# A change to a kernel

A Trainium2 kernel in raw Bass. Each change is traced through the code before it is run; then its result is given, and at the end why.

## The inputs

From the reference program:

~~~python
kernel_name = 'mk_gnn_preln_d2_gnn_r32_9a9099'
~~~

The reference program's inputs, by name, type and shape:

~~~text
x: float32 [50000, 128]
src: int32 [100000]
dst: int32 [100000]
edge_attr_64: float32 [1650000, 64]
L0_gnn_Wl1: float32 [128, 128]
L0_gnn_bl1: float32 [128]
L0_gnn_Wr1: float32 [128, 128]
L0_gnn_Wlh: float32 [2, 128, 128]
L0_gnn_blh: float32 [2, 128]
L0_gnn_Wrh: float32 [2, 128, 128]
L1_gnn_W: float32 [128, 128]
L1_gnn_att_src: float32 [128]
L1_gnn_att_dst: float32 [128]
L1_gnn_bias: float32 [128]
L1_gnn_We: float32 [64, 128]
L1_gnn_be: float32 [128]
~~~

## The kernel

This version passes the check below. Parts that the changes do not touch are left out, as marked.

~~~python
import concourse.bass as bass
from concourse import mybir
from contextlib import ExitStack
F32 = mybir.dt.float32
BF16 = mybir.dt.bfloat16
I32 = mybir.dt.int32
ALU = mybir.AluOpType
ACT = mybir.ActivationFunctionType
AX = mybir.AxisListType
P = 128
N = 50000
E = 100000
D = 128
TILE = 2 * P
NG = -(-N // TILE)
NPAD = NG * TILE
TAIL = N - (NG - 1) * TILE
BEYOND = 1 << 20
NW = 3
SG = 4
NSG = NG // SG
SW = 2 * SG + 1
NWIN = NSG * SW
CH = 5
RUN = CH * P
BAND = [0, 0, 1, 1, 1]
HALF = NG // 2
UNROLL = 12
WRING = UNROLL // SG * SW
MRING = SW
RING = 4
DEEP = 12
GRING = UNROLL // SG
NRING = 6
NT = -(-N // P)
NE = -(-E // P)
TAIL_T = N - (NT - 1) * P
NAT_P, NAT = 125, 800
CW = 132
FAR = float(1 << 18)
NOWHERE = -1000.0
BIG = 2.0 ** 126
CUT = 2.0 ** 100
LAYERS = 3
EP = (E // (RUN + 1) + 2) * (RUN + 1)
class Step:
# ... lines 47 to 56 left out
        self.there = i is not None or 0 <= off < NG
# ... lines 58 to 63 left out
    def at(self, d):
        return Step(self.i, self.off + d)
    def uses(self, ring):
        return self.off // ring if self.i is None else (UNROLL // ring) * self.i + self.off // ring
def steps(eng, late, body):
    for t in range(NG + late):
        body(Step(None, t))
def ahead(s, d):
    return [s.at(k) for k in range(d + 1)] if s.i is None and s.t == 0 else [s.at(d)]
def in_phase(q):
    return NG // DEEP + (q < NG % DEEP)
def gathered(q):
    return NW if q % SG == 0 else NW - 1
def columns(n):
    return (P, P + P) if n == 0 else (0, P) if n == SW - 1 else (0, TILE)
def wait(eng, sem, value):
    if not isinstance(value, int) or value > 0:
        eng.wait_ge(sem, value)
class Count:
    def __init__(self, sem):
        self.sem, self.base, self.per, self.i, self.n = sem, 0, 0, 0, 0
    def begin(self, per, i):
        self.per, self.i, self.n = per, i, 0
    def inc(self, instruction, by=1):
        instruction.then_inc(self.sem, by)
        self.n += by
    def now(self):
        return self.at(self.n)
    def at(self, n):
        return self.i * self.per + (self.base + n)
    def end(self, steps):
        assert self.n == self.per, (self.n, self.per)
        self.base += self.per * steps
def build(nc, x, src, dst, wl1, bl1, wr1, wlh, blh, wrh, w_gat, att_s, att_d, bias, out):
    ctx = ExitStack()
    with ctx:
        def sb(name, shape, dt=F32):
            return ctx.enter_context(nc.sbuf_tensor(name, shape, dt))
        def sem(name):
            return ctx.enter_context(nc.semaphore(name))
        tab = [nc.dram_tensor(f"tab{i}", [2 * NPAD, D], F32).ap() for i in range(2)]
        gen_h = nc.dram_tensor("gen_h", [NT * P, CW], F32).ap()
        gen_s = nc.dram_tensor("gen_s", [NT * P, CW], F32).ap()
        edges = [nc.dram_tensor(f"edges{i}", [EP], I32).ap() for i in range(2)]
        tab_c = nc.dram_tensor("tab_c", [NPAD, CW], F32).ap()
        x1_d = nc.dram_tensor("x1_d", [NPAD, D], F32).ap()
# ... lines 110 to 142 left out
        w_valid = [cmp_m[0:HALF, 0:RUN], cmp_n[0:HALF, 0:RUN]]
        w_int = sb("w_int", [HALF, 2, RUN], I32)
        qty = sb("qty", [HALF, 4, RUN])
        extra = sb("extra", [HALF, 1])
# ... lines 147 to 149 left out
        zero4 = sb("zero4", [HALF, 4])
        odd_i = sb("odd_i", [HALF, 1], I32)
        even = sb("even", [HALF, 1])
        carry = sb("carry", [HALF, 1])
        shift_m = sb("shift_m", [HALF, HALF])
        off_h = sb("off_h", [HALF, 2, 2])
        step_h = sb("step_h", [HALF, 2])
        stat = sb("stat", [P, 8])
        stat_sb = sb("stat_sb", [1, 8])
        flag_f = sb("flag_f", [1, 8])
        flag = sb("flag", [1, 1], I32)
        place = sb("place", [P, NG, CH])
        vals = sb("vals", [P, NG, CH, 4], BF16)
        cmask = sb("cmask", [P, 2, CH, TILE], BF16)
        placed = sb("placed", [P, NWIN, 4])
        idx = sb("idx", [P, NWIN], I32)
        dcol = sb("dcol", [P, NWIN])
        empty = sb("empty", [P, NWIN])
        ibuf = sb("ibuf", [P, GRING, SW], I32)
        rows = sb("rows", [P, WRING, CW])
        sage = sb("sage", [P, 26 * D * 2])
        own = sage[:, 0:2048].rearrange("p (r j d) -> p r j d", r=RING, j=2)
        xin = sb("xin", [P, RING, 2, D])
        mask = sb("mask", [P, MRING, TILE])
        gu = sage[:, 2048:4096].rearrange("p (r j d) -> p r j d", r=RING, j=2)
        h = sage[:, 4096:4608].rearrange("p (b d) -> p b d", b=2)
        h_t = sage[:, 4608:5120].rearrange("p (b d) -> p b d", b=2)
        act = sage[:, 5120:5376].rearrange("p (j d) -> p j d", j=2)
        zed = sage[:, 5376:5632].rearrange("p (j d) -> p j d", j=2)
        x1 = sage[:, 5632:6144].rearrange("p (b j d) -> p b j d", b=2, j=2)
        x1b = sage[:, 6144:6656].rearrange("p (b j d) -> p b j d", b=2, j=2)
        early = gu[0:HALF, :, :, :].rearrange("p r j d -> p (r j d)")
        w_hi = early[:, 0:RUN]
        w_d = early[:, RUN:3 * RUN].rearrange("p (q e) -> p q e", q=2)
        cnt = sb("cnt", [P, 2])
        inv = sb("inv", [P, NG, 2])
        bst = sb("bst", [P, 2, 6])
# ... lines 187 to 189 left out
        nmr = sb("nmr", [P, 2, 2])
        own_c = sb("own_c", [P, DEEP, 2, CW])
        cut = sb("cut", [P, WRING, TILE], BF16)
        prob = sage[:, 0:2304].rearrange("p (w n) -> p w n", w=SW)
        node_of = sage[:, 2304:3840].bitcast(BF16).rearrange("p (r e) -> p r e", r=NRING)
        x1c = sage[:, 3840:5376].rearrange("p (r j d) -> p r j d", r=NRING, j=2)
# ... lines 196 to 226 left out
        g1 = sb("g1", [P, 8])
        w_idx = sb("w_idx", [P, 1], I32)
        g_x = sb("g_x", [P, D])
        g_x1 = sb("g_x1", [P, D])
        g_x1b = sb("g_x1b", [P, D])
        g_h = sb("g_h", [P, D])
        g_t = sb("g_t", [P, 2 * P])
        g_st = sb("g_st", [P, 6])
        g_mv = sb("g_mv", [P, 2])
        g_out = sb("g_out", [P, D])
        bank = [ctx.enter_context(nc.psum_tensor(f"bank{i}", [P, 512], F32)) for i in range(8)]
        ps_agg = [bank[0], bank[1]]
        ps_t = [bank[2], bank[3]]
        ps_g = [bank[4], bank[5]]
        ps_u = [bank[6], bank[7]]
        ps_place = [bank[0], bank[1], bank[0]]
        ps_z = [bank[0], bank[1]]
        ps_e = bank[2]
        ps_o = bank[4:8]
        def pair(bk, w=D, stride=D):
            return bk[:, 0:2 * stride].rearrange("p (j w) -> p j w", j=2)[:, :, 0:w]
        names = ("const_g const_v prep_v prep_p prep_ld nat_ld nxt_ld wt_ld row_ld run_ld "
                 "wt_ps wt_cp first_ps idx_g cm_done pl_ps pl_cp prep_end "
                 "x_ld0 x_ld1 x_ld2 x_ld3 own_ld0 own_ld1 own_ld2 own_ld3 ibuf_cp mask_done agg_done cnt_v inv_v "
                 "z_v h_v ln_v ln_a rs_v nmr_v h_a tr_done ht_cp dense_done g_cp u_cp st0 st1 st2 "
                 "st3 x1_v x1b_v stx0 stx1 "
                 "one_v turn cl0 cl1 cl2 cl3 cl4 cl5 cl6 cl7 cl8 cl9 cl10 cl11 cx0 cx1 cx2 cx3 cx4 cx5 cut_v sc_a zm_done "
                 "mx_v mt_a ad_a fs_v pf_a br_done hs_v pr_a t1_v "
                 "pv_done res_v cd_v bn_v out0 out1 zrow flag_v flag_ps wg_cp flag_rdy "
                 "ge_ld0 ge_rows0 ge_st0 ge_ld1 ge_rows1 ge_st1 ge_ld2 ge_rows2 ge_st2 ge_ld3 ge_rows3 ge_st3 "
                 "gn_ld0 gn_st0 gn_ld1 gn_st1 gn_ld2 gn_st2 gn_ld3 gn_st3 gn_ld4 gn_st4 ge_v ge_a ge_m gn_v gn_a "
                 "gn_m low_g edge_st prep_seq turn_v turn_s chain_v chain_ps shift_g").split()
        S = {n: sem(n) for n in names}
        row_ld = [sem(f"row_ld{q}") for q in range(DEEP)]
        def rows_there(eng, g, ph):
            eng.wait_ge(row_ld[g.q], 16 * gathered(g.q) * ((ph - 1) * in_phase(g.q) + g.uses(DEEP) + 1))
        block = ctx.enter_context(nc.Block())
        def tab_rows(t, p):
            return tab[p][bass.ds(t * (2 * TILE), 2 * TILE), :].rearrange("(j p r) d -> p j (r d)", j=2, r=2)
        def node_rows(a, t):
            return a[bass.ds(t * TILE, TILE), :].rearrange("(j p) d -> p j d", j=2)
        def sync_program(eng):
            wt = S["wt_ld"]
# ... lines 270 to 297 left out
        def fast_sync(eng):
            def load_x(s):
                ld = S[f"x_ld{s.r}"]
                if s.last:
                    eng.dma_start(xin[0:TAIL, s.r, 0, :], x[N - TAIL:N, :]).then_inc(ld, 16)
                else:
                    eng.dma_start(xin[:, s.r, :, :], node_rows(x, s.t)).then_inc(ld, 16)
            def store(o, ph):
                eng.wait_ge(S["g_cp"], ph * NG + o.t + 1)
                eng.wait_ge(S["u_cp"], ph * NG + o.t + 1)
                eng.dma_start(tab_rows(o.t, ph % 2), gu[:, o.r, :, :]).then_inc(S[f"st{o.r}"], 16)
            def phase0(s):
                for g in ahead(s, 2):
                    if g.there:
                        wait(eng, S["h_a"], g.t - RING + 1)
                        load_x(g)
                if s.at(-5).there:
                    store(s.at(-5), 0)
# ... lines 316 to 321 left out
                def load(g):
                    wait(eng, S["h_v"], ka + g.t - RING + 1)
                    eng.dma_start(own[:, g.r, :, :], tab_rows(g.t, (ph - 1) % 2)).then_inc(S[f"own_ld{g.r}"], 16)
                    if ph == LAYERS:
                        wait(eng, S["x1_v"], g.t - RING + 1)
                        load_x(g)
                def phase(s):
                    for g in ahead(s, 2):
                        if g.there:
                            load(g)
                    if ph < LAYERS and s.at(-3).there:
                        store(s.at(-3), ph)
                    if ph == LAYERS and s.at(-1).there:
                        o = s.at(-1)
                        eng.wait_ge(S["x1b_v"], o.t + 1)
                        eng.dma_start(node_rows(x1_d, o.t), x1b[:, o.b, :, :]).then_inc(S[f"stx{o.b}"], 16)
                    if ph == LAYERS and s.at(-5).there:
                        o = s.at(-5)
                        eng.wait_ge(S["g_cp"], ph * NG + o.t + 1)
                        eng.dma_start(node_rows(tab_c, o.t), gu[:, o.r, :, 0:CW]).then_inc(S[f"st{o.r}"], 16)
# ... lines 342 to 349 left out
            def phase_c(s):
                for g in ahead(s, 4):
                    if g.there:
                        wait(eng, S["res_v"], g.t - DEEP + 1)
                        eng.dma_start(own_c[:, g.q, :, :], node_rows(tab_c, g.t)).then_inc(S[f"cl{g.q}"], 16)
                g = s.at(-3)
                if g.there:
                    wait(eng, S["res_v"], g.t - NRING + 1)
                    eng.dma_start(x1c[:, g.n, :, :], node_rows(x1_d, g.t)).then_inc(S[f"cx{g.n}"], 16)
                o = s.at(-8)
                if o.there:
                    eng.wait_ge(S["res_v"], o.t + 1)
                    if o.last:
                        eng.dma_start(out[N - TAIL:N, :], res[0:TAIL, o.b, 0, :]).then_inc(S[f"out{o.b}"], 16)
                    else:
                        eng.dma_start(node_rows(out, o.t), res[:, o.b, :, :]).then_inc(S[f"out{o.b}"], 16)
# ... lines 366 to 368 left out
        def gpsimd_program(eng):
# ... lines 370 to 396 left out
            for q in range(2):
                eng.indirect_dma_start(out=row_d[:, q, :], out_offset=None,
                                       in_=dst.rearrange("(p a) -> p a", a=NAT),
                                       in_offset=bass.IndirectOffsetOnAxis(ap=row_i[:, q:q + 1], axis=0)
                                       ).then_inc(S["row_ld"], 16)
            eng.wait_ge(S["prep_v"], 2)
            eng.wait_ge(S["edge_st"], 64)
            view = [a.rearrange("(p a) -> p a", a=RUN + 1) for a in edges]
            for q in range(2):
                for a, to in zip(view, (run_s, run_d)):
                    eng.indirect_dma_start(out=to[:, q, :], out_offset=None, in_=a,
                                           in_offset=bass.IndirectOffsetOnAxis(ap=start_i[:, q:q + 1], axis=1)
                                           ).then_inc(S["run_ld"], 16)
            eng.wait_ge(S["flag_rdy"], 1)
            ok = eng.value_load(flag[0:1, 0:1], min_val=0, max_val=1)
            with eng.If(ok):
                fast_gpsimd(eng)
            with eng.Else():
                general_gpsimd(eng)
        def fast_gpsimd(eng):
            eng.wait_ge(S["zrow"], 2)
            for ph in range(1, LAYERS + 2):
                ka = (ph - 1) * NG
                for r in range(RING):
                    eng.wait_ge(S[f"st{r}"], 16 * (ph * NG // RING))
                table = tab[(ph - 1) % 2] if ph <= LAYERS else tab_c
                width = D if ph <= LAYERS else CW
                last = 2 * NPAD - 1 if ph <= LAYERS else NPAD - 1
                def gathers(s):
                    if not s.there:
                        return
                    eng.wait_ge(S["ibuf_cp"], (ph - 1) * NSG + s.uses(SG) + 1)
                    if ph <= LAYERS:
                        wait(eng, S["agg_done"], ka + s.t - DEEP + 2)
                    else:
                        wait(eng, S["pv_done"], s.t - DEEP + 2)
                    if s.i is not None:
                        eng.sem_inc(S["turn"], 1)
                    for w in s.new:
                        eng.indirect_dma_start(out=rows[:, s.win[w], 0:width], out_offset=None, in_=table,
                                               in_offset=bass.IndirectOffsetOnAxis(
                                                   ap=ibuf[:, s.g, 2 * s.k + w:2 * s.k + w + 1], axis=0),
                                               bounds_check=last, oob_is_err=False
                                               ).then_inc(row_ld[s.q], 16)
                if ph == LAYERS + 1:
                    eng.wait_ge(S["agg_done"], LAYERS * NG)
                steps(eng, 0, gathers)
        def scalar_program(eng):
            for n in range(7):
                eng.wait_ge(S["wt_ps"], n + 1)
                to = wcat[:, n // 2, (n % 2) * D:(n % 2 + 1) * D] if n < 6 else w_t[:, :]
                eng.activation(to, bank[n][:, 0:P], ACT.Copy).then_inc(S["wt_cp"], 1)
            eng.activation(wg[:, 0:D], w_raw[:, 6, :], ACT.Copy).then_inc(S["wt_cp"], 1)
            eng.wait_ge(S["wt_ps"], 8)
            eng.activation(wg[:, D:D + 2], bank[0][:, 0:2], ACT.Copy).then_inc(S["wg_cp"], 1)
            for q in range(2):
                for k in range(4):
                    n = 4 * q + k
                    eng.wait_ge(S["prep_p"], n + 1)
                    view = bank[n % 4 + 2][:, 0:CH * HALF].rearrange("p (c t) -> p t c", c=CH)
                    to = place[:, :, :].rearrange("p (t u) c -> p t u c", u=2)[:, :, q, :] if k == 0 else \
                        vals[:, :, :, k - 1].rearrange("p (t u) c -> p t u c", u=2)[:, :, q, :]
                    eng.activation(to, view, ACT.Copy).then_inc(S["pl_cp"], 1)
            eng.wait_ge(S["flag_rdy"], 1)
            ok = eng.value_load(flag[0:1, 0:1], min_val=0, max_val=1)
# ... lines 462 to 465 left out
        def fast_scalar(eng):
            def norm_scale(g, k):
                eng.wait_ge(S["ln_v"], k + 1)
                eng.activation(std[:, g.b, :], mv[:, g.b, :, 1], ACT.Sqrt, bias=eps[:, 0:1]).then_inc(S["ln_a"], 1)
            def norm(g, k, kb, tile, at):
                eng.wait_ge(S["nmr_v"], k + 1)
                wait(eng, S["tr_done"], kb + g.t - 1)
                for j in range(2):
                    a = eng.activation(h[:, g.b, j * D:(j + 1) * D], tile[:, at, j, :], ACT.Relu,
                                       bias=nmr[:, g.b, j:j + 1], scale=rstd[:, g.b, j:j + 1])
                a.then_inc(S["h_a"], 1)
            def ht_copy(g, kb):
                eng.wait_ge(S["tr_done"], kb + g.t + 1)
                wait(eng, S["dense_done"], kb + g.t - 1)
                eng.activation(h_t[:, g.b, :], ps_t[g.b][:, 0:2 * P], ACT.Copy).then_inc(S["ht_cp"], 1)
            def g_copy(g, kb, width=D):
                eng.wait_ge(S["dense_done"], kb + g.t + 1)
                wait(eng, S[f"st{g.r}"], 16 * (kb // RING + g.uses(RING)))
                eng.activation(gu[:, g.r, :, 0:width], pair(ps_g[g.b], width, TILE), ACT.Copy).then_inc(S["g_cp"], 1)
            def phase0(s):
                if s.at(-1).there:
                    norm_scale(s.at(-1), s.t - 1)
                if s.at(-2).there:
                    norm(s.at(-2), s.t - 2, 0, xin, s.at(-2).r)
                if s.at(-3).there:
                    ht_copy(s.at(-3), 0)
                if s.at(-4).there:
                    g_copy(s.at(-4), 0)
                o = s.at(-2)
                if o.there and o.k == SG - 1:
                    eng.wait_ge(S["pl_ps"], o.t + 1)
                    eng.activation(placed[:, bass.ds(o.w - 2 * o.k, SW), 0:3],
                                   ps_place[o.g][:, 0:SW * 4].rearrange("p (w v) -> p w v", v=4)[:, :, 0:3],
                                   ACT.Copy).then_inc(S["prep_end"], 1)
            steps(eng, 4, phase0)
            def idx_copy(g, ph):
                for n in range(SG):
                    f = g.at(n)
                    wait(eng, row_ld[f.q], 16 * gathered(f.q) * ((ph - 1) * in_phase(f.q) + f.uses(DEEP)))
                eng.activation(ibuf[:, g.g, :], idx[:, bass.ds(g.w, SW)], ACT.Copy,
                               scale=1.0 if ph <= LAYERS else 0.5).then_inc(S["ibuf_cp"], 1)
            eng.wait_ge(S["idx_g"], 1)
            for ph in range(1, LAYERS + 1):
                kb = ph * NG
                def phase(s):
                    if ph == LAYERS and s.at(-2).there:
                        norm(s.at(-2), NG + s.t - 2, kb, x1, s.b)
                    if ph == LAYERS and s.at(-3).there:
                        ht_copy(s.at(-3), kb)
                    o = s.at(-3 if ph < LAYERS else -5)
                    if o.there:
                        g_copy(o, kb, D if ph < LAYERS else D + 2)
                    for g in ahead(s, 8):
                        if g.there and g.k == 0:
                            idx_copy(g, ph)
                    if ph < LAYERS and s.at(-1).there:
                        ht_copy(s.at(-1), kb)
                    if ph == LAYERS and s.at(-1).there:
                        norm_scale(s.at(-1), NG + s.t - 1)
                steps(eng, 5 if ph == LAYERS else 3, phase)
            def phase_c(s):
                for g in ahead(s, 8):
                    if g.there and g.k == 0:
                        idx_copy(g, LAYERS + 1)
                if s.there:
                    eng.wait_ge(S["cut_v"], s.t + 1)
                    rows_there(eng, s, LAYERS + 1)
                    wait(eng, S["zm_done"], s.t - 2)
                    for w in s.new:
                        a, b = columns(2 * s.k + w)
                        m = eng.activation(score[:, 2 * s.k + w, a:b], cut[:, s.win[w], a:b], ACT.Identity,
                                           bias=rows[:, s.win[w], D:D + 1])
                    m.then_inc(S["sc_a"], 1)
                o = s.at(-1)
                if o.there:
                    eng.wait_ge(S["mx_v"], o.t + 1)
                    wait(eng, S["br_done"], o.uses(SG) - 1)
                    eng.activation(node_of[:, o.n, :], ps_z[o.b][:, :], ACT.Identity, scale=1.0 / CUT,
                                   bias=ones[:, 0:1]).then_inc(S["mt_a"], 1)
                    if s.k == 0:
                        eng.wait_ge(S["fs_v"], 10 * o.uses(SG) + 5)
                        eng.activation(pself[:, :], dself[:, :], ACT.Exp).then_inc(S["pf_a"], 1)
                o = s.at(-5)
                if o.there:
                    eng.wait_ge(S["hs_v"], 4 * o.uses(SG) + 4)
                    wait(eng, S["pv_done"], o.t - 2)
                    for w in o.new:
                        a, b = columns(2 * o.k + w)
                        m = eng.activation(prob[:, 2 * o.k + w, a:b], cut[:, o.win[w], a:b], ACT.Exp,
                                           bias=ed[:, o.g, 2 * o.k + w:2 * o.k + w + 1])
                    m.then_inc(S["pr_a"], 1)
# ... lines 557 to 589 left out
        def fast_tensor(eng):
            eng.wait_ge(S["pl_cp"], 8)
            def placing(s):
                eng.wait_ge(S["cm_done"], s.t + 1)
                if s.k == 0:
                    wait(eng, S["prep_end"], s.uses(SG) - (s.g > 0))
                to = ps_place[s.g]
                for w in range(NW):
# ... lines 598 to 606 left out
            def turn_h(g, kb, ready, n):
                eng.wait_ge(ready, n)
                wait(eng, S["ht_cp"], kb + g.t - 1)
                for j in range(2):
                    m = eng.transpose(ps_t[g.b][:, j * P:(j + 1) * P], h[:, g.b, j * D:(j + 1) * D], ident[:, :])
                m.then_inc(S["tr_done"], 1)
            def dense(g, kb, w_g, w_u, width):
                eng.wait_ge(S["ht_cp"], kb + g.t + 1)
                wait(eng, S["g_cp"], kb + g.t - 1)
                if w_u is not None:
                    wait(eng, S["u_cp"], kb + g.t - 1)
                for j in range(2):
                    m = eng.matmul(ps_g[g.b][:, j * TILE:j * TILE + width], h_t[:, g.b, j * P:(j + 1) * P], w_g,
                                   start=True, stop=True)
                    if w_u is not None:
                        m = eng.matmul(ps_u[g.b][:, j * TILE:j * TILE + D], h_t[:, g.b, j * P:(j + 1) * P], w_u,
                                       start=True, stop=True)
                m.then_inc(S["dense_done"], 1)
            def phase0(s):
                if s.at(-2).there:
                    turn_h(s.at(-2), 0, S["h_a"], s.t - 1)
                if s.at(-1).there:
                    placing(s.at(-1))
                if s.at(-3).there:
                    dense(s.at(-3), 0, wcat[:, 0, 0:D], wcat[:, 0, D:2 * D], D)
            steps(eng, 3, phase0)
            for ph in range(1, LAYERS + 1):
                kb = ph * NG
                ka = (ph - 1) * NG
                def phase(s):
                    if s.there:
                        eng.wait_ge(S["mask_done"], ka + s.t + 1)
                        wait(eng, S["z_v"], ka + s.t - 1)
                        rows_there(eng, s, ph)
                        for w, j, m0 in ((0, 0, 0), (1, 0, 1), (1, 1, 2), (2, 1, 3)):
                            c0 = P * (1 - m0 % 2)
                            eng.matmul(ps_agg[s.b][:, j * TILE:j * TILE + D + 1],
                                       mask[:, s.win[w] % MRING, c0:c0 + P], rows[:, s.win[w], 0:D + 1],
                                       start=(m0 % 2 == 0), stop=False)
                            if m0 == 1:
                                eng.wait_ge(S[f"own_ld{s.r}"], 16 * (ka // RING + s.uses(RING) + 1))
                            if m0 % 2:
                                m = eng.matmul(ps_agg[s.b][:, j * TILE:j * TILE + D], ident[:, :],
                                               own[:, s.r, j, 0:D], start=False, stop=True)
                        m.then_inc(S["agg_done"], 1)
                    if ph < LAYERS:
                        if s.at(-1).there:
                            turn_h(s.at(-1), kb, S["h_v"], ka + s.t)
                        if s.at(-2).there:
                            dense(s.at(-2), kb, wcat[:, ph, 0:D], wcat[:, ph, D:2 * D], D)
                    else:
                        if s.at(-3).there:
                            turn_h(s.at(-3), kb, S["h_a"], NG + s.t - 2)
                        if s.at(-4).there:
                            dense(s.at(-4), kb, wg[:, :], None, D + 2)
# ... lines 662 to 664 left out
            def phase_c(s):
                if s.there:
                    eng.wait_ge(S["sc_a"], s.t + 1)
                    wait(eng, S["mt_a"], s.t - 1)
                    for j in range(2):
                        for n in range(2):
                            m = eng.transpose(ps_z[s.b][:, j * TILE + n * P:j * TILE + (n + 1) * P],
                                              score[:, 2 * s.k + j + n, (1 - n) * P:(2 - n) * P], ident[:, :])
                    m.then_inc(S["zm_done"], 1)
                o = s.at(-6)
                if o.there:
                    eng.wait_ge(S["pr_a"], o.t + 1)
                    wait(eng, S["res_v"], o.t - SG + 1)
                    for j in range(2):
                        for n in range(2):
                            m = eng.matmul(ps_o[o.k][:, j * TILE:j * TILE + D + 3],
                                           prob[:, 2 * o.k + j + n, (1 - n) * P:(2 - n) * P],
                                           rows[:, o.win[j + n], 0:D + 3], start=(n == 0), stop=(n == 1))
                    m.then_inc(S["pv_done"], 1)
                o = s.at(-1)
                if o.there and s.k == 0:
                    eng.wait_ge(S["mt_a"], o.t + 1)
                    eng.wait_ge(S["fs_v"], 10 * o.uses(SG) + 10)
                    wait(eng, S["hs_v"], 4 * o.uses(SG))
                    for w in range(SW):
                        for h in (w - 1, w):
                            if 0 <= h < 2 * SG:
                                f = o.at(h // 2 - SG + 1)
                                at = (h % 2) * TILE + (w - h) * P
                                m = eng.matmul(ps_e[:, 6 * w:6 * w + 6], node_of[:, f.n, at:at + P],
                                               adm_b[:, h, :, :].rearrange("p v k -> p (v k)"),
                                               start=(h == max(w - 1, 0)), stop=(h == min(w, 2 * SG - 1)))
                    m.then_inc(S["br_done"], 1)
            steps(eng, 6, phase_c)
        def vector_program(eng):
# ... lines 700 to 706 left out
            def op(ins):
                seq[0] += 1
                ins.then_inc(S["prep_seq"], 1)
                eng.wait_ge(S["prep_seq"], seq[0])
# ... lines 711 to 740 left out
            eng.sem_inc(S["prep_v"], 1)
            eng.wait_ge(S["row_ld"], 32)
            for q in range(2):
                op(eng.tensor_scalar(cmp_n[0:HALF, :], row_d[:, q, :], thr[0:HALF, q:q + 1], None, ALU.is_lt))
# ... lines 745 to 823 left out
        def fast_vector(eng, op):
            eng.wait_ge(S["pl_cp"], 8)
            def place_mask(s):
                wait(eng, S["pl_ps"], s.t - 1)
                for c in range(CH):
                    m = eng.tensor_scalar(cmask[:, s.b, c, :], iota_c[:, BAND[c] * P:BAND[c] * P + TILE],
                                          place[:, bass.ds(s.t, 1), c:c + 1].rearrange("p t c -> p (t c)"),
                                          None, ALU.is_equal)
                m.then_inc(S["cm_done"], 1)
            def stats(g, k, tile, at):
                wait(eng, S["ln_v"], k)
                for j in range(2):
                    m = eng.bn_stats(bst[:, j, :], tile[:, at, j, :])
                m.then_inc(S["bn_v"], 1)
            def stats_end(g, k):
                eng.wait_ge(S["bn_v"], k + 1)
                if g.i is not None:
                    eng.sem_inc(S["turn_v"], 1)
                for j in range(2):
                    m = eng.bn_aggr(mv[:, g.b, j, :], bst[:, j, :])
                m.then_inc(S["ln_v"], 1)
            def scale(g, k):
                eng.wait_ge(S["ln_a"], k + 1)
                wait(eng, S["h_a"], k - 1)
                eng.reciprocal(rstd[:, g.b, :], std[:, g.b, :]).then_inc(S["rs_v"], 1)
            def shift(g, k):
                eng.wait_ge(S["rs_v"], k + 1)
                eng.scalar_tensor_tensor(nmr[:, g.b, :], mv[:, g.b, :, 0], -1.0, rstd[:, g.b, :], ALU.mult,
                                         ALU.mult).then_inc(S["nmr_v"], 1)
            def u_copy(g, kb, layer):
                eng.wait_ge(S["dense_done"], kb + g.t + 1)
                wait(eng, S[f"st{g.r}"], 16 * (kb // RING + g.uses(RING)))
                eng.tensor_tensor(gu[:, g.r, :, D:2 * D], pair(ps_u[g.b], D, TILE),
                                  b_bc[:, layer, :].unsqueeze(1).to_broadcast([P, 2, D]), ALU.add
                                  ).then_inc(S["u_cp"], 1)
            def phase0(s):
                if s.there:
                    eng.wait_ge(S[f"x_ld{s.r}"], 16 * (s.uses(RING) + 1))
                    stats(s, s.t, xin, s.r)
                if s.at(-1).there:
                    scale(s.at(-1), s.t - 1)
                if s.at(-4).there:
                    u_copy(s.at(-4), 0, 0)
                if s.at(-1).there:
                    shift(s.at(-1), s.t - 1)
                if s.there:
                    place_mask(s)
                    stats_end(s, s.t)
            steps(eng, 4, phase0)
            eng.wait_ge(S["prep_end"], NSG)
            pv = placed[:, :, :]
            idx_f = idx[:, :]
            dc_f = dcol[:, :]
            op(eng.tensor_scalar(dc_f, pv[:, :, 2], -1.0, None, ALU.add))
            op(eng.tensor_scalar(empty[:, :], dc_f, 0.0, FAR, ALU.is_lt, ALU.mult))
            op(eng.scalar_tensor_tensor(empty[:, :], pv[:, :, 1], 2.0, empty[:, :], ALU.mult, ALU.add))
            op(eng.scalar_tensor_tensor(idx_f, pv[:, :, 0], 512.0, empty[:, :], ALU.mult, ALU.add))
            eng.sem_inc(S["idx_g"], 1)
            def masks(g, to, io, done, w, value):
                if w not in g.new:
                    return
                a, b = columns(2 * g.k + w)
                node = dcol[:, bass.ds(g.w + w, 1)]
                if value is None:
                    m = eng.tensor_scalar(to[:, g.win[w] % MRING, a:b], io[:, a:b], node, None, ALU.is_equal)
                else:
                    m = eng.tensor_scalar(to[:, g.win[w], a:b], io[:, a:b], node, value, ALU.not_equal, ALU.mult)
                if w == NW - 1:
                    m.then_inc(S[done], 1)
            for ph in range(1, LAYERS + 1):
                ka = (ph - 1) * NG
                kb = ph * NG
                if ph == LAYERS:
                    for r in range(RING):
                        eng.wait_ge(S[f"st{r}"], 16 * (ph * NG // RING))
                    eng.memset(gu[:, :, :, D + 2:CW], 1.0).then_inc(S["one_v"], 1)
                def phase(s):
                    def mask_part(w):
                        g = s.at(1)
                        if g.there:
                            if w == 0:
                                wait(eng, S["agg_done"], ka + g.t - 1)
                            masks(g, mask, iota, "mask_done", w, None)
                    if s.i is None and s.t == 0:
                        for w in range(NW):
# ... lines 909 to 912 left out
                    if s.there:
                        eng.wait_ge(S["agg_done"], k + 1)
                        acc_ps = pair(ps_agg[s.b], D + 1, TILE)
                        if ph == 1:
                            eng.tensor_scalar(cnt[:, :], acc_ps[:, :, D], 1.0, None, ALU.add).then_inc(S["cnt_v"], 1)
                    if s.there:
                        mask_part(0)
                        inv_t = inv[:, bass.ds(s.t, 1), :].rearrange("p t j -> p (t j)")
                        if ph == 1:
                            eng.wait_ge(S["cnt_v"], k + 1)
                            eng.reciprocal(inv_t, cnt[:, :]).then_inc(S["inv_v"], 1)
                        mask_part(1)
                        mask_part(2)
                        if ph == 1:
                            eng.wait_ge(S["inv_v"], k + 1)
                        wait(eng, S["h_v"], k)
                        for j in range(2):
# ... lines 930 to 946 left out
                    if ph == LAYERS:
                        if s.there:
                            eng.wait_ge(S["h_v"], k + 1)
                            eng.wait_ge(S[f"x_ld{s.r}"], 16 * (NG // RING + s.uses(RING) + 1))
                            wait(eng, S["h_a"], NG + s.t - 1)
                            eng.tensor_tensor(x1[:, s.b, :, :], act[:, :, :], xin[:, s.r, :, :], ALU.add
                                              ).then_inc(S["x1_v"], 1)
                        o = s.at(-1)
                        if o.there:
                            scale(o, NG + o.t)
                            wait(eng, S[f"stx{o.b}"], 16 * o.uses(2))
                            eng.tensor_tensor(x1b[:, o.b, :, :], x1[:, o.b, :, :],
                                              b_bc[:, LAYERS, :].unsqueeze(1).to_broadcast([P, 2, D]), ALU.add
# ... lines 960 to 962 left out
            def phase_c(s):
                def cut_part(g, w):
                    if g.there:
                        if w == 0:
                            wait(eng, S["pr_a"], g.t - DEEP + 2)
                        masks(g, cut, iota_b, "cut_v", w, -CUT)
                if s.i is None and s.t == 0:
# ... lines 970 to 974 left out
                if front:
                    for n in range(SG):
                        f = s.at(n - SG)
                        eng.wait_ge(S[f"cl{f.q}"], 16 * (f.uses(DEEP) + 1))
                    q0 = s.at(-SG).q
                    oc = own_c[:, q0:q0 + SG, :, :].rearrange("p r j c -> p (r j) c")
                    base = 10 * o.uses(SG)
                    fs = S["fs_v"]
                    wait(eng, S["br_done"], o.uses(SG))
                    eng.wait_ge(S["mx_v"], o.t + 1)
                    eng.tensor_tensor(top[:, :], mx[:, :], oc[:, :, D], ALU.max).then_inc(fs, 1)
                    wait(eng, S["pf_a"], o.uses(SG))
                    eng.tensor_tensor(zs[:, 1, :], oc[:, :, D], oc[:, :, D + 1], ALU.add)
                    eng.tensor_copy(adm[:, :, 0], oc[:, :, D + 1])
# ... lines 989 to 1006 left out
                if r.there:
                    eng.wait_ge(S["pv_done"], r.t + 1)
                    if r.k == 0:
                        eng.wait_ge(S["fs_v"], 10 * r.uses(SG) + 10)
                    eng.scalar_tensor_tensor(dsum[:, :], pair(ps_r, D + 3, TILE)[:, :, D + 2], 1e-16,
                                             pself_2[:, r.g, 2 * r.k:2 * r.k + 2], ALU.add, ALU.add
# ... lines 1013 to 1029 left out
                if front:
                    eng.wait_ge(fs, base + 8)
                    eng.tensor_tensor(adm_b[:, :, :, 2], adm_r[:, :, :], adm_b[:, :, :, 1], ALU.subtract
                                      ).then_inc(fs, 1)
                    eng.wait_ge(S["pf_a"], o.uses(SG) + 1)
                    eng.tensor_scalar(pself_2[:, o.g, :], pself[:, :], 2.0, None, ALU.mult).then_inc(fs, 1)
                b = s.at(-2)
# ... lines 1037 to 1039 left out
                if back:
                    at = 4 * b.uses(SG)
                    w0 = b.win[0] - 2 * b.k
                    eng.wait_ge(S["br_done"], b.uses(SG) + 1)
                    eng.tensor_reduce(edge_v[:, :, :].rearrange("p w v -> p (w v)"),
                                      pse.rearrange("p (a k) -> p a k", k=3), AX.X, ALU.add).then_inc(hs, 1)
# ... lines 1046 to 1049 left out
                if back:
                    eng.wait_ge(hs, at + 1)
                    eng.tensor_tensor(ez[:, :], rows[:, w0:w0 + SW, D], edge_v[:, :, 0], ALU.add).then_inc(hs, 1)
                if r.there:
                    eng.wait_ge(S["cd_v"], 2 * r.t + 2)
                    eng.wait_ge(S["t1_v"], r.t + 1)
                    eng.wait_ge(S[f"cx{r.n}"], 16 * (r.uses(NRING) + 1))
                    wait(eng, S[f"out{r.b}"], 16 * r.uses(2))
                    m = eng.scalar_tensor_tensor(res[:, r.b, 0, :], part_o[:, 0, :], rden[:, 0:1],
                                                 x1c[:, r.n, 0, :], ALU.mult, ALU.add)
# ... lines 1060 to 1066 left out
                if back:
                    eng.wait_ge(hs, at + 3)
                    wait(eng, S["pr_a"], b.t - DEEP + 1)
                    eng.tensor_tensor(ed[:, b.g, :], el[:, :], edge_v[:, :, 1], ALU.subtract).then_inc(hs, 1)
            steps(eng, 7, phase_c)
        NODE_V, NODE_M, NODE_A = (4, 5, 5, 12, 12), (0, 2, 2, 4, 0), (2, 1, 1, 4, 1)
        def tile_of(a, t, w=None):
            rows_ = a[bass.ds(t * P, P), :] if not isinstance(t, int) else a[t * P:(t + 1) * P, :]
            return rows_ if w is None else rows_[:, 0:w]
        def node_loop(eng, body):
            with eng.Fori(0, NT - 1) as t:
                body(t, P)
            body(NT - 1, TAIL_T)
# ... lines 1080 to 1117 left out
        def general_gpsimd(eng):
            stored = {0: 32, 1: 32, 2: 32, 3: 48}
            v_base = 0
            for ph in range(LAYERS + 1):
                ld, rw, st = Count(S[f"ge_ld{ph}"]), Count(S[f"ge_rows{ph}"]), Count(S[f"ge_st{ph}"])
                eng.wait_ge(S[f"gn_st{ph}"], stored[ph] * NT)
                table = gen_h if ph < LAYERS else tab_c[0:NT * P, :]
                k = 3 if ph == LAYERS else 2
                v_n = 7 + 1 if ph < LAYERS else 18
                with eng.Fori(0, NE) as i:
                    ld.begin(32, i)
                    rw.begin(16 * k, i)
                    st.begin(16, i)
                    for c in range(2):
                        ld.inc(eng.dma_start(se[:, c:c + 1],
                                             edges[c][bass.ds(i * P, P)].rearrange("(p a) -> p a", a=1)), 16)
                    eng.wait_ge(S[f"ge_ld{ph}"], ld.now())
                    eng.sem_inc(S["turn"], 1)
                    for to, frm, c in ((g_row, table, 0), (g_sum, gen_s, 1), (g_dst, table, 1))[:k]:
                        rw.inc(eng.indirect_dma_start(out=to[:, :], out_offset=None, in_=frm,
                                                      in_offset=bass.IndirectOffsetOnAxis(ap=se[:, c:c + 1], axis=0),
                                                      bounds_check=N - 1, oob_is_err=False), 16)
                    eng.wait_ge(S["ge_v"], i * v_n + (v_base + v_n))
                    eng.sem_inc(S["turn"], 1)
                    st.inc(eng.indirect_dma_start(out=gen_s,
                                                   out_offset=bass.IndirectOffsetOnAxis(ap=w_idx[:, :], axis=0),
                                                  in_=g_new[:, :], in_offset=None,
                                                  bounds_check=N - 1, oob_is_err=False), 16)
                    eng.wait_ge(S[f"ge_st{ph}"], st.now())
                    eng.sem_inc(S["turn"], 1)
                for c in (ld, rw, st):
                    c.end(NE)
                v_base += v_n * NE
        def general_scalar(eng):
            v_base = m_base = 0
            for ph in range(LAYERS + 2):
                vn = NODE_V[ph]
                mn = NODE_M[ph]
                if ph == LAYERS + 1:
                    with eng.Fori(0, NE) as i:
# ... lines 1158 to 1161 left out
                        eng.wait_ge(S["ge_m"], i * 4 + (2 * NE * LAYERS + 3))
                        eng.activation(wide[:, :], bank[2][:, 0:P], ACT.Copy).then_inc(S["ge_a"], 1)
                def body(t, n):
                    def a(ins):
                        ins.then_inc(S["gn_a"], 1)
                    def v_at(n):
                        eng.wait_ge(S["gn_v"], t * vn + (v_base + n))
                    def m_at(n):
                        eng.wait_ge(S["gn_m"], t * mn + (m_base + n))
# ... lines 1171 to 1240 left out
            def edge_ids(o, i, kb):
                eng.wait_ge(S[f"ge_ld{kb // NE}"], i * 32 + 32)
                o(eng.tensor_copy(df[:, :], se[:, 1:2]))
                o(eng.tensor_scalar(wide[:, :], ones[:, :], df[:, 0:1], None, ALU.mult))
            def first_of(o):
                o(eng.tensor_tensor(tmp[:, :], same[:, :], low[:, :], ALU.mult))
                o(eng.tensor_reduce(g1[:, 0:1], tmp[:, :], AX.X, ALU.max))
                o(eng.tensor_scalar(g1[:, 1:2], g1[:, 0:1], FAR, None, ALU.mult))
                o(eng.tensor_tensor(w_idx[:, :], g1[:, 1:2], df[:, :], ALU.add))
# ... lines 1250 to 1253 left out
                    def o(ins):
                        ev.inc(ins)
                        eng.wait_ge(S["ge_v"], ev.now())
# ... lines 1257 to 1268 left out
                    def o(ins):
                        ev.inc(ins)
                        eng.wait_ge(S["ge_v"], ev.now())
# ... lines 1272 to 1304 left out
                    def o(ins):
                        nv.inc(ins)
                        eng.wait_ge(S["gn_v"], nv.now())
                    def stats_of(tile):
                        o(eng.bn_stats(g_st[:, :], tile))
                        if n == P:
                            eng.sem_inc(S["turn_v"], 1)
                        o(eng.bn_aggr(g_mv[:, :], g_st[:, :]))
                    def scale_of(a_at):
                        eng.wait_ge(S["gn_a"], t * an + (a_base + a_at))
                        o(eng.reciprocal(g1[:, 1:2], g1[:, 0:1]))
                        o(eng.scalar_tensor_tensor(g1[:, 2:3], g_mv[:, 0:1], -1.0, g1[:, 1:2], ALU.mult, ALU.mult))
# ... lines 1317 to 1359 left out
_INS = ['x', 'src', 'dst', 'L0_gnn_Wl1', 'L0_gnn_bl1', 'L0_gnn_Wr1', 'L0_gnn_Wlh', 'L0_gnn_blh', 'L0_gnn_Wrh',
        'L1_gnn_W', 'L1_gnn_att_src', 'L1_gnn_att_dst', 'L1_gnn_bias']
def kernel(**inputs):
# ... lines 1363 to 1368 left out
    for name in _INS:
        a = _np.ascontiguousarray(inputs[name])
        arrays[f"in_{name}"] = a
        args.append(nc.dram_tensor(f"in_{name}", a.shape, _mybir.dt.from_np(a.dtype), kind="ExternalInput").ap())
    args.append(nc.dram_tensor("out_0", (N, D), _mybir.dt.float32, kind="ExternalOutput").ap())
# ... lines 1374 to 1376 left out
~~~

## The check

Each version is built for the chip and then run in the instruction-level simulator with its race detector on. The run must end, and the outputs must be finite and agree with the reference within bounds. A version can fail by a data race, a semaphore race, a deadlock, NaN or inf, wrong values, a read of memory that it has not written, or a refusal by the build. The simulator fills memory that was never written with NaN and refuses most reads of bytes that still belong to an earlier tile.

## Change 1, to the kernel above

~~~diff
--- before.py
+++ after.py
@@ -165,7 +165,8 @@
         idx = sb("idx", [P, NWIN], I32)
         dcol = sb("dcol", [P, NWIN])
         empty = sb("empty", [P, NWIN])
-        ibuf = sb("ibuf", [P, GRING, SW], I32)
+        empty_c = place[:, :, :].rearrange("p t c -> p (t c)")[:, 0:NWIN]
+        idx_c = sb("idx_c", [P, NWIN], I32)
         rows = sb("rows", [P, WRING, CW])
         sage = sb("sage", [P, 26 * D * 2])
         own = sage[:, 0:2048].rearrange("p (r j d) -> p r j d", r=RING, j=2)
@@ -247,7 +248,7 @@
             return bk[:, 0:2 * stride].rearrange("p (j w) -> p j w", j=2)[:, :, 0:w]
         names = ("const_g const_v prep_v prep_p prep_ld nat_ld nxt_ld wt_ld row_ld run_ld "
                  "wt_ps wt_cp first_ps idx_g cm_done pl_ps pl_cp prep_end "
-                 "x_ld0 x_ld1 x_ld2 x_ld3 own_ld0 own_ld1 own_ld2 own_ld3 ibuf_cp mask_done agg_done cnt_v inv_v "
+                 "x_ld0 x_ld1 x_ld2 x_ld3 own_ld0 own_ld1 own_ld2 own_ld3  mask_done agg_done cnt_v inv_v "
                  "z_v h_v ln_v ln_a rs_v nmr_v h_a tr_done ht_cp dense_done g_cp u_cp st0 st1 st2 "
                  "st3 x1_v x1b_v stx0 stx1 "
                  "one_v turn cl0 cl1 cl2 cl3 cl4 cl5 cl6 cl7 cl8 cl9 cl10 cl11 cx0 cx1 cx2 cx3 cx4 cx5 cut_v sc_a zm_done "
@@ -415,17 +416,18 @@
                 general_gpsimd(eng)
         def fast_gpsimd(eng):
             eng.wait_ge(S["zrow"], 2)
+            eng.wait_ge(S["idx_g"], 1)
             for ph in range(1, LAYERS + 2):
                 ka = (ph - 1) * NG
                 for r in range(RING):
                     eng.wait_ge(S[f"st{r}"], 16 * (ph * NG // RING))
                 table = tab[(ph - 1) % 2] if ph <= LAYERS else tab_c
+                source = idx if ph <= LAYERS else idx_c
                 width = D if ph <= LAYERS else CW
                 last = 2 * NPAD - 1 if ph <= LAYERS else NPAD - 1
                 def gathers(s):
                     if not s.there:
                         return
-                    eng.wait_ge(S["ibuf_cp"], (ph - 1) * NSG + s.uses(SG) + 1)
                     if ph <= LAYERS:
                         wait(eng, S["agg_done"], ka + s.t - DEEP + 2)
                     else:
@@ -435,7 +437,7 @@
                     for w in s.new:
                         eng.indirect_dma_start(out=rows[:, s.win[w], 0:width], out_offset=None, in_=table,
                                                in_offset=bass.IndirectOffsetOnAxis(
-                                                   ap=ibuf[:, s.g, 2 * s.k + w:2 * s.k + w + 1], axis=0),
+                                                   ap=source[:, s.w + w:s.w + w + 1], axis=0),
                                                bounds_check=last, oob_is_err=False
                                                ).then_inc(row_ld[s.q], 16)
                 if ph == LAYERS + 1:
@@ -498,13 +500,6 @@
                                    ps_place[o.g][:, 0:SW * 4].rearrange("p (w v) -> p w v", v=4)[:, :, 0:3],
                                    ACT.Copy).then_inc(S["prep_end"], 1)
             steps(eng, 4, phase0)
-            def idx_copy(g, ph):
-                for n in range(SG):
-                    f = g.at(n)
-                    wait(eng, row_ld[f.q], 16 * gathered(f.q) * ((ph - 1) * in_phase(f.q) + f.uses(DEEP)))
-                eng.activation(ibuf[:, g.g, :], idx[:, bass.ds(g.w, SW)], ACT.Copy,
-                               scale=1.0 if ph <= LAYERS else 0.5).then_inc(S["ibuf_cp"], 1)
-            eng.wait_ge(S["idx_g"], 1)
             for ph in range(1, LAYERS + 1):
                 kb = ph * NG
                 def phase(s):
@@ -515,18 +510,12 @@
                     o = s.at(-3 if ph < LAYERS else -5)
                     if o.there:
                         g_copy(o, kb, D if ph < LAYERS else D + 2)
-                    for g in ahead(s, 8):
-                        if g.there and g.k == 0:
-                            idx_copy(g, ph)
                     if ph < LAYERS and s.at(-1).there:
                         ht_copy(s.at(-1), kb)
                     if ph == LAYERS and s.at(-1).there:
                         norm_scale(s.at(-1), NG + s.t - 1)
                 steps(eng, 5 if ph == LAYERS else 3, phase)
             def phase_c(s):
-                for g in ahead(s, 8):
-                    if g.there and g.k == 0:
-                        idx_copy(g, LAYERS + 1)
                 if s.there:
                     eng.wait_ge(S["cut_v"], s.t + 1)
                     rows_there(eng, s, LAYERS + 1)
@@ -874,11 +863,14 @@
             pv = placed[:, :, :]
             idx_f = idx[:, :]
             dc_f = dcol[:, :]
+            place_c = empty_c[:, :]
             op(eng.tensor_scalar(dc_f, pv[:, :, 2], -1.0, None, ALU.add))
             op(eng.tensor_scalar(empty[:, :], dc_f, 0.0, FAR, ALU.is_lt, ALU.mult))
+            op(eng.tensor_tensor(place_c, pv[:, :, 1], empty[:, :], ALU.add))
+            op(eng.scalar_tensor_tensor(idx_c[:, :], pv[:, :, 0], 256.0, place_c, ALU.mult, ALU.add))
             op(eng.scalar_tensor_tensor(empty[:, :], pv[:, :, 1], 2.0, empty[:, :], ALU.mult, ALU.add))
-            op(eng.scalar_tensor_tensor(idx_f, pv[:, :, 0], 512.0, empty[:, :], ALU.mult, ALU.add))
-            eng.sem_inc(S["idx_g"], 1)
+            eng.scalar_tensor_tensor(idx_f, pv[:, :, 0], 512.0, empty[:, :], ALU.mult, ALU.add
+                                     ).then_inc(S["idx_g"], 1)
             def masks(g, to, io, done, w, value):
                 if w not in g.new:
                     return
~~~

### Trace

**Step 1. The diff, hunk by hunk.**
- Buffers: `ibuf` [P, 3, 9] I32 is removed. `idx_c` [P, NWIN] I32 is added. `empty_c` becomes a view of the first NWIN floats of `place`.
- Names: semaphore `ibuf_cp` is removed.
- `fast_gpsimd`: gains `eng.wait_ge(S["idx_g"], 1)` and `source = idx` or `idx_c`, and loses the `ibuf_cp` wait.
- Gather: the offset operand becomes `source[:, s.w + w:s.w + w + 1]`.
- `fast_scalar`: `idx_copy`, its `row_ld` waits, its `idx_g` wait and both call sites go.
- `fast_vector`: two new ops write `place_c` and `idx_c`. The `idx` instruction loses its `op` wait and carries `idx_g` itself.

**Step 2. Sizes and indices.** NG = ceil(50000/256) = 196, NSG = 49, SW = 9, NWIN = 441. `place` holds 196·5 = 980 floats per partition, so `[:, 0:NWIN]` is inside it, and "p t c -> p (t c)" is contiguous. SBUF changes by 441·4 − 108 = +1656 bytes per partition. Many allocations are left out, so the total cannot be formed.

**Step 3. Does `s.w + w` name the same window as before?** The Step class is partly left out, but printed uses fix `w`. `placed[:, bass.ds(o.w - 2 * o.k, SW)]` gives the supergroup base, and the removed copy took `idx[:, bass.ds(g.w, SW)]` at k = 0. Hence w = 9·(t//4) + 2k. The old operand was column 2k + w of that copied group.
- t = 0: columns 0, 1, 2 both ways.
- t = 98 (k = 2, supergroup 24): base 216 + 4 = 220, columns 221 and 222. The old version took entries 5 and 6 of group 24, which are the same.
- t = 195: 432 + 6 = 438, with the last column 440, below 441.

The masks use `dcol[:, bass.ds(g.w + w, 1)]`, the same column. `steps` builds `Step(None, t)`, so these are Python integers. The mapping is preserved.

**Step 4. Are the values right?** `empty` is first FAR = 262144 where `dc_f` < 0, otherwise 0. The added op makes place_c = pv1 + empty, and idx_c = 256·pv0 + pv1 + empty. Only after that does `empty` become 2·pv1 + empty, and idx = 512·pv0 + that. The old phase-4 index was 0.5·idx = 256·pv0 + pv1 + FAR/2.

Valid entries are identical. Empty entries were at least 131072 and are now at least 262144. Both exceed `last` = NPAD − 1 = 50175, so with `oob_is_err=False` both are skipped. All numbers are below 2^24, where the Trainium skill says the Vector engine's fp32 arithmetic is exact for integers. Phases 1 to 3 used scale 1.0 and now read `idx` itself.

Each operand is legal: fp32 SBUF inputs, an I32 SBUF output as `idx` already had, and a [P, 1] I32 column as offset.

**Step 5. Do the new Vector ops race among themselves?** `place_c` is written under `op`, which increments `prep_seq` and waits for it. `idx_c` reads it afterwards, also under `op`. The overwrite of `empty` follows completed reads. The final instruction reads `empty` after its `op` wait. Nothing later in the printed Vector code reads `idx` or writes `empty`, so dropping the wait after that instruction leaves no dependent neighbour. The next ones are the mask writes, which read `dcol`, completed four ops earlier. `seq[0]` counts only instructions that increment `prep_seq`, so its waits stay exact.

**Step 6. Is `place` dead when it is overwritten?** Scalar writes it in prep (`pl_cp`), and Vector waits `pl_cp` 8. Its printed reader is `place_mask`, on Vector. The last one, at t = 195, increments `cm_done`. Tensor's `placing` waits `cm_done` ≥ t + 1, and Scalar's placed-copy waits `pl_ps` ≥ o.t + 1 before `prep_end`. Vector's `eng.wait_ge(S["prep_end"], NSG)` precedes the new write, so all 196 mask reads have completed by semaphore and not merely by queue order. No later printed line reads `place`.

**Step 7. Does the gather see complete index columns?** `idx_g` is attached to the `idx` instruction, so it fires on completion. `idx_c` was finished before that instruction issued, because its `op` waited. One `idx_g` wait on the gpsimd queue therefore orders both buffers for every later gather. Neither buffer is written again, so no write-after-read remains. Could that wait hang? Vector's path to `idx_g` needs `pl_cp`, phase 0 and `prep_end`, none of which needs a gather behind that wait. It closes.

**Step 8. What did the removed waits protect?** `idx_copy` waited on `row_ld` so that `ibuf` could be rewritten while earlier gathers might still read offsets. With `ibuf` gone, that hazard is gone. Two things could have depended on them indirectly.

First, reuse of `rows` slots within a phase. Gather t = 12 waits agg_done ≥ ka + 2, so tiles 0 and 1 have been consumed, and window 2 is shared with tile 1. Tensor's tile 0 waited its `row_ld[0]` value before that, so a second increment round on `row_ld[0]` cannot meet the earlier wait. At t = 100 it is agg_done ≥ ka + 90, which covers tiles 88 and 89. In phase 4 the same holds with `pv_done`. Scalar's `rows_there` and Vector's `ez` read precede `pr_a` and so `pv_done`.

**Step 9. And across phases?** 441 mod 27 = 9, so tiles 192 to 195 lie in slots 0 to 8, the slots tile 0 of the next phase starts on. The wait `ka + s.t - DEEP + 2` gives only ka − 10 at t = 0, which alone would not cover tile 195. But each phase opens with `eng.wait_ge(S[f"st{r}"], 16 * (ph * NG // RING))`, which is 49·ph stores on every ring. The last store waits `g_cp`, then `dense_done`, which follows tile 195's aggregation. Phase 4 also waits `agg_done` ≥ 588. The slots are free and the semaphore rounds are separated.

**Step 10. Did `ibuf_cp` order any initialisation of `rows` before the first gather?** That initialisation is not printed. If it were on Scalar in prep, Scalar's later `prep_end` precedes `idx_g`. If on Vector, it precedes `idx_g` in that stream, as before. The old chain passed through `idx_g` as well, so nothing upstream of it is lost.

**Step 11. Do any waits on removed names stay?** The printed uses of `ibuf`, `ibuf_cp` and `idx_copy` all go with the diff. Scalar's loops keep `steps(eng, 5 if ph == LAYERS else 3, phase)` and their own counters, and no counter included the copies.

**Step 12. Weighing.** No fault was found. The riskiest access is the direct gather offset read of `idx_c`, closed by the `op` wait on its write and the `idx_g` wait in `fast_gpsimd`. The second is the reuse of `place`, closed by `prep_end` at NSG. What remains open is SBUF space for 1656 more bytes, whose total is not printed. The forecast is a pass.

Verdict before the run: it passes the check (chance of passing: 88 in 100).

### Result

The version passed the check. It also gave the right result on a Trainium2 chip.

## Why change 1 passed

A near version failed with a data race:

~~~text
RaceCondition: Single-core race (core 0)
READ(idx) without proper synchronization with prior op WRITE(idx) which is DVE instruction #2485, but this READ is only synchronized with DVE instructions through #2479.
Prior Instruction I-46171 : DVE TensorScalarPtr wait:S[prep_seq]>=126 out=[dt.int32@idx_set:[[441, 128], [1, 441]]] in=[dt.float32@placed_set:[[1764, 128], [4, 441]], 512, dt.float32@empty_set:[[441, 128], [1, 441]]] op0=AluOpType.mult reverse0=False op1=AluOpType.add reverse1=False apply_transpose=False is_tensor_scalar_addr=False is_scalar_tensor_tensor=True is_tensor_tensor_scan=False negate_second_output=False  update:S[idx_g]++1
[cut]
~~~

From that version to this one:

~~~diff
--- before.py
+++ after.py
@@ -417,4 +417,5 @@
         def fast_gpsimd(eng):
             eng.wait_ge(S["zrow"], 2)
+            eng.wait_ge(S["idx_g"], 1)
             for ph in range(1, LAYERS + 2):
                 ka = (ph - 1) * NG
~~~

The likeliest break is the moved read. The gathers used to take offsets from `ibuf`, which Scalar copied after its own `idx_g` wait, and Pool waited `ibuf_cp`. Both go, and the gathers read `idx` and `idx_c`, written by Vector, directly. The one added line `eng.wait_ge(S["idx_g"], 1)` in `fast_gpsimd` replaces that chain. The increment sits on the last of the six Vector instructions and fires on completion. `idx_c` was already complete, because its `op` waits. Neither buffer is written again, so one wait serves all phases.

The near version lacks only that line. Its message names the `idx` write, #2485 with `S[idx_g]++1`, and says the read is synchronized only through #2479, six earlier. The reader is cut from the message; likely it is a Pool gather. Six is the length of this Vector block, so #2479 is likely the last `u_copy`, reached through `u_cp` and the `st` waits; those order the table, not the indices.

The other risk, `place_c` overwriting `place`, is closed by `eng.wait_ge(S["prep_end"], NSG)`.

The deciding rule, from the code and the message, is that a reader on another engine needs a wait that shows the write complete. The PSUM page of the Trainium skill adds that increments on an engine instruction fire on its completion.

The trace in hindsight. The forecast was right. Step 7 decided it: `idx_g` on the last `idx` instruction, waited on the gpsimd queue, orders both index buffers; the near version's race on `idx` confirms that this wait is needed. Recounted numbers agree: 441 windows, 1656 more bytes, column 440 at t = 195, limit 50175, slots 0 to 8, 588.



Left-out lines carry part of steps 3 and 8 (`Step`, `win`), step 6 (the rest of `placing`) and step 10, a guess about where `rows` is initialised. The pass settles the open SBUF doubt, and the simulator reported no race on `place` or `rows`. The chip run gave the right result.

To carry over. When a change removes an intermediate copy and its semaphore, check that each engine now reading the source directly waits on a completion that shows the source's final write complete; waits on the data being gathered need not order the gather's index buffer.
